# A change to a kernel

A Trainium2 kernel in raw Bass. Each change is traced through the code before it is run; then its result is given, and at the end why.

## The inputs

From the reference program:

~~~python
kernel_name = 'mk_adj_preln_d4_adj_r2_318d94'
~~~

The reference program's inputs, by name, type and shape:

~~~text
x: float32 [2048, 128]
adj: float32 [2048, 2048]
L1_gnn_W: float32 [128, 256]
L1_gnn_b: float32 [128]
L2_gnn_conv_w: float32 [7, 128, 128]
L2_gnn_conv_b: float32 [7, 128]
L2_gnn_pool_w: float32 [3, 128]
L2_gnn_bn_g: float32 [7, 128]
L2_gnn_bn_b: float32 [7, 128]
L3_gnn_weight: float32 [256, 128]
~~~

## The kernel

This version passes the check below. Parts that the changes do not touch are left out, as marked.

~~~python
import concourse.bass as bass
from concourse import mybir
from contextlib import ExitStack
F32 = mybir.dt.float32
F16 = mybir.dt.float16
BF16 = mybir.dt.bfloat16
I32 = mybir.dt.int32
U32 = mybir.dt.uint32
ALU = mybir.AluOpType
ACT = mybir.ActivationFunctionType
AX = mybir.AxisListType
P = 128
N0 = 2048
NL = [N0 >> l for l in range(4)]
TL = [n // P for n in NL]
QL = [max(1, n // 512) for n in NL]
CW = [min(512, n) for n in NL]
S = 2048.0
SY = 16.0
# ... lines 20 to 27 stand in the diff
        self.count = [0] * 8
        self.at = {}
        self.turn = {"aux": 0}
    def plan(self, stage, n, banks=None):
        for i in range(n):
            b = banks[i % len(banks)] if banks else 4 + self.turn["aux"] % 4
            if not banks:
                self.turn["aux"] += 1
            self.at[(stage, i)] = (b, self.count[b])
            self.count[b] += 1
    def bank(self, stage, i=0):
        return self.at[(stage, i)][0]
    def wait_free(self, pe, stage, i=0):
        b, nth = self.at[(stage, i)]
        if nth:
            pe.wait_ge(self.free[b], nth)
    def filled(self, ins, stage, i=0):
        ins.then_inc(self.full[self.at[(stage, i)][0]], 1)
    def wait_full(self, eng, stage, i=0):
        b, nth = self.at[(stage, i)]
        eng.wait_ge(self.full[b], nth + 1)
    def read(self, ins, stage, i=0):
        ins.then_inc(self.free[self.at[(stage, i)][0]], 1)
    def wait_read(self, eng, stage, i=0):
        b, nth = self.at[(stage, i)]
        eng.wait_ge(self.free[b], nth + 1)
class Steps:
    def __init__(self, eng, sem):
        self.eng, self.sem, self.n = eng, sem, 0
    def did(self, ins):
        ins.then_inc(self.sem, 1)
        self.n += 1
    def settle(self):
        self.eng.wait_ge(self.sem, self.n)
def graph_stack_kernel(nc, x, adj, sage_w, sage_b, conv_w, conv_b, pool_w, bn_g, bn_b, cat_w, out, debug=None):
    ctx = ExitStack()
    with ctx:
        def sb(name, shape, dt=F32):
            return ctx.enter_context(nc.sbuf_tensor(name, shape, dt))
        sems = {}
        def sem(name):
            if name not in sems:
                sems[name] = ctx.enter_context(nc.semaphore(name))
            return sems[name]
# ... lines 72 to 79 stand in the diff
        def view(base, kb, shape, dt=F32):
            size = 1
            for n in shape:
                size *= n
            words = size * (4 if dt in (F32, I32, U32) else 2) // 4
            a = base[:, int(kb * 256):int(kb * 256) + words]
            if dt != F32:
                a = a.bitcast(dt)
            if len(shape) == 2:
                a = a.rearrange("p (a b) -> p a b", a=shape[0])
            return a
        at_hi = view(big, 0, [16, N0], F16)
        at_lo = view(big, 64, [16, N0], F16)
        atp = [at_hi, at_lo]
        h_nat = view(mid, 0, [16, P])
        zT0 = view(mid, 8, [N0])
        hT = view(mid, 16, [N0])
        xh = view(mid, 24, [16, P], F16)
        xl = view(mid, 28, [16, P], F16)
# ... lines 99 to 112 stand in the diff
        sagew = view(mid, 54, [256])
        sagewT = view(mid, 53, [256])
        biased = view(mid, 50, [4, P])
# ... lines 116 to 122 stand in the diff
        res = {0: res0[:, :], 1: view(mid, 36, [NL[1]]), 2: view(mid, 50, [NL[2]])}
        dn_row = {0: view(mid, 40, [N0]), 1: view(mid, 32, [NL[1]]), 2: view(mid, 52, [NL[2]]),
# ... lines 125 to 130 left out
        bst = [view(big, 104 + 4 * s, [1024]) for s in range(2)]
        nst = [view(big, 88 + 4 * s, [1024]) for s in range(2)]
# ... lines 133 to 143 stand in the diff
            return view(big, 64, [TL[l], NL[l + 1]]), view(big, 80, [TL[l], NL[l + 1]])
        ident = sb("ident", [P, P])
        ident16 = sb("ident16", [P, P], F16)
        plus_s = sb("plus_s", [P, P], F16)
# ... lines 148 to 153 stand in the diff
        cols = sb("cols", [P, 24])
        rnorm = sb("rnorm", [P, 6])
# ... lines 156 to 163 left out
        rsum = {l: sb(f"rsum{l}", [P, TL[l], 2]) for l in (1, 2, 3)}
        bnst = sb("bnst", [P, 4, 6])
# ... lines 166 to 172 stand in the diff
        free = [sem(f"bank{b}_free") for b in range(8)]
        bk = Banks(full, free)
        accs = [0, 1, 2, 3]
# ... lines 176 to 184 left out
        bk.plan("out1", 4)
        bk.plan("hT2", 4)
# ... lines 187 to 199 stand in the diff
            bk.plan(f"selL0_{rt}", 4)
        bk.plan("selB0_0", 4)
        for c in range(8):
# ... lines 203 to 208 left out
            else:
                if c < 7:
# ... lines 211 to 216 stand in the diff
            bk.plan(f"dnrow{l}", QL[l])
            plan_gcn(l)
            if l < 3:
                plan_pool(l)
                for rt in range(TL[l + 1]):
                    bk.plan(f"selL{l}_{rt}", QL[l])
# ... lines 223 to 231 stand in the diff
        bk.plan("unet_nat", 4)
        bk.plan("prod3", 4, accs)
        bk.plan("hT3", 4)
        bk.plan("out3", 4)
        levels, down, up, convs = range(4), (1, 2), (2, 1, 0), range(7)
        signals = {
            "ln_mv": [(s, 16) for s in range(4)], "ln_std": [(s, 4) for s in range(4)],
            "ln_r": [(s, 4) for s in range(4)], "ln_h": [(s, 16) for s in range(4)],
            "x_hi": [(s, 4) for s in (1, 3)], "x_lo": [(s, 4) for s in (1, 3)],
# ... lines 241 to 255 stand in the diff
            signals[f"gs_in_{r}"] = signals[f"bs_in_{r}"] = [(l, 8 * TL[l + 1]) for l in down]
        def at(name, stage, n):
            before = 0
            for s, total in signals[name]:
                if s == stage:
                    return sem(name), before + n
                before += total
            raise KeyError((name, stage))
        def aux(stage, i=0):
            return ps[:, bk.bank(stage, i), :]
        def xin_of(g):
            return {0: hT, 1: feat1, 2: feat2, 3: feat3, 4: xin, 5: xin, 6: hT}[g]
# ... lines 268 to 271 left out
        def scratch(l):
            if l == 0:
                return srow0, cmp0, pay0, xs0
            return srow_s, cmp_s, pay_s, xs_s
        def blk(t):
            return slice((t % 4) * P, (t % 4 + 1) * P)
        def chunk_tiles(l, q):
            return range(4 * q, min(4 * q + 4, TL[l]))
        def ring_row_in(eng, it):
            eng.wait_ge(sem(f"row_in{it % 4}"), 16 * (it // 4 + 1))
        def sel_read(eng, l, c):
            if l == 1:
                bk.wait_read(eng, f"sel0_{c}_0")
                bk.wait_read(eng, f"sel0_{c}_1")
            else:
                bk.wait_read(eng, f"sel{l - 1}_{c}")
# ... lines 288 to 291 left out
        def _(sp):
# ... lines 293 to 298 left out
            for it in range(16):
                if it >= 4:
                    sp.wait_ge(sem("row_used_pe"), it - 3)
                    if it % 2:
                        sp.wait_ge(sem("rows_dve"), (it - 4) // 2 + 1)
                    else:
                        sp.wait_ge(sem("rows_act"), (it - 4) // 2 + 1)
                    sp.wait_ge(sem("colacc"), it - 3)
                sp.dma_start(ring[it % 4], adj[it * P:(it + 1) * P, :]).then_inc(sem(f"row_in{it % 4}"), 16)
# ... lines 308 to 317 stand in the diff
            bk.wait_read(sp, "adjT", 62)
            bk.wait_read(sp, "adjT", 63)
            for j in range(2):
# ... lines 321 to 331 stand in the diff
                    sel_read(sp, l, c)
                    sp.dma_start(at_dram[l][c * P:(c + 1) * P, :], aT[l][:, c, :]).then_inc(sem("aT_out"), 16)
                for rt in range(TL[l]):
                    for q in range(QL[l]):
# ... lines 336 to 347 stand in the diff
            for jt in range(0, 16, 4):
# ... lines 349 to 365 stand in the diff
            for q in range(4):
                bk.wait_read(sp, "out3", q)
                sp.dma_start(out[q * 512:(q + 1) * 512, :].rearrange("(t p) d -> p t d", p=P),
                             x_nat[:, 4 * q:4 * q + 4, :]).then_inc(sem("out"), 16)
            sp.wait_ge(sem("out"), 64)
        @block.gpsimd
        def _(pool):
            for tile in (ident[:, :], ident16[:, :], plus_s[:, :], minus_s[:, :], below):
# ... lines 374 to 379 stand in the diff
                                   (below, 1.0, ALU.is_ge)):
                nc.gpsimd.affine_select(out=tile, in_=tile, compare_op=op, fill=fill,
                                        base=0, pattern=[[-1, P]], channel_multiplier=1)\
# ... lines 383 to 389 stand in the diff
                if it >= 2:
# ... lines 391 to 394 left out
                if it:
                    pool.wait_ge(sem("colacc"), it)
                    nc.gpsimd.tensor_tensor(colacc, colacc, a, ALU.add).then_inc(sem("colacc"), 1)
                else:
                    nc.gpsimd.tensor_copy(colacc, a).then_inc(sem("colacc"), 1)
            def gather(dst, src, index, done):
# ... lines 401 to 426 stand in the diff
            def gather_l0(rt):
                if rt >= 3:
                    bk.wait_full(pool, f"selL0_{rt - 3}", 3)
                gather(g_ring[rt % 3], adj, p0(rt), sem(f"g_in{rt % 3}"))
            def gather_b0(c):
                if c >= 2:
                    bk.wait_full(pool, f"selB0_{c - 2}", 3)
                for j in range(2):
                    gather(b_ring[c % 2][j], atp_dram[j], p0(c), sem(f"b_in{c % 2}"))
# ... lines 436 to 438 left out
            gather_l0(3)
# ... lines 440 to 452 stand in the diff
                for rt in range(TL[l + 1]):
                    if rt >= 2:
                        for q in range(QL[l]):
                            bk.wait_full(pool, f"selL{l}_{rt - 2}", q)
                            bk.wait_full(pool, f"selB{l}_{rt - 2}", q)
# ... lines 458 to 471 stand in the diff
                bk.wait_full(act, stage, i)
                bk.read(nc.scalar.activation(dst, src, ACT.Copy, **kw), stage, i)
# ... lines 474 to 532 left out
            def conv(g):
# ... lines 534 to 537 left out
                for q in range(QL[l]):
                    bk.wait_full(act, f"y{g}", q)
                    ts = chunk_tiles(l, q)
                    for t in ts:
# ... lines 542 to 545 left out
                        else:
# ... lines 547 to 552 stand in the diff
                    nc.scalar.activation(z, z, ACT.Identity if g == 6 else ACT.Relu, bias=cols[:, g:g + 1])\
# ... lines 554 to 558 left out
                for q in range(QL[l]):
                    sl = slice(q * w, (q + 1) * w)
                    nc.scalar.activation(bn_out(g)[:, sl], z_of(g)[:, sl], ACT.Identity,
                                         bias=bnp[:, 5:6], scale=bnp[:, 4:5]).then_inc(sem("bn"), 1)
            def pooling(l):
                bk.wait_read(act, f"scol{l}")
                nc.scalar.activation(vals[:, 0:TL[l]], scol[:, 0:TL[l]], ACT.Tanh).then_inc(sem("vals"), 1)
                act.wait_ge(*at("vals", l, 1))
                pay = scratch(l)[2]
                for q in range(QL[l]):
                    bk.wait_full(act, f"pay{l}", q)
                    ts = chunk_tiles(l, q)
                    for t in ts:
                        ins = nc.scalar.activation(pay[:, t, 0:P], aux(f"pay{l}", q)[:, blk(t)],
# ... lines 573 to 582 stand in the diff
                    w = CW[l + 1]
                    copy_out(f"xs{l}", q, dst[:, q * w:(q + 1) * w], aux(f"xs{l}", q)[:, 0:w])
            def natural_rows(l):
                for rt in range(TL[l]):
# ... lines 587 to 589 left out
                    for q in range(QL[l]):
                        bk.wait_full(act, f"nat{l}_{rt}", q)
# ... lines 592 to 599 left out
            layernorm(2, False)
# ... lines 601 to 607 stand in the diff
                    nc.scalar.activation(sel_l[0][:, 4 * q:4 * q + 4, rt * P:(rt + 1) * P],
                                         aux(f"selL0_{rt}", q).rearrange("p (a b) -> p a b", a=4), ACT.Copy, scale=S)\
                        .then_inc(sem("sel_hi"), 1)
            def sel_b0(c):
                if c >= 3:
                    for half in range(2):
                        bk.wait_full(act, f"sel0_{c - 3}_{half}")
                for q in range(2):
# ... lines 616 to 621 stand in the diff
            for rt in range(4):
# ... lines 623 to 628 left out
            for c in range(1, 8):
# ... lines 630 to 640 stand in the diff
                dn_row_out(l, f"dnrow{l}")
# ... lines 642 to 648 stand in the diff
                            copy_out(f"selL{l}_{rt}", q, lsel(l)[0][:, 4 * q:4 * q + n, rt * P:(rt + 1) * P],
# ... lines 650 to 655 stand in the diff
                    dn_row_out(0, "dnrow0b")
# ... lines 657 to 661 left out
        def _(dve):
            own = Steps(dve, sem("dve_own"))
# ... lines 664 to 724 left out
            def add_message(q):
                bk.wait_full(dve, "msg_nat", q)
                for t in range(4 * q, 4 * q + 4):
                    ins = V.scalar_tensor_tensor(x_nat[:, t, :], aux("msg_nat", q)[:, blk(t)], csum[:, 0, t:t + 1],
# ... lines 729 to 748 left out
                V.tensor_scalar(degs[:, 2, 0:n], degs[:, 0, 0:n], 0.0, None, ALU.is_gt).then_inc(sem("deg"), 1)
                dve.wait_ge(*at("deg", l, 1))
                V.tensor_scalar(degs[:, 0, 0:n], degs[:, 0, 0:n], 1e-30, None, ALU.max).then_inc(sem("deg"), 1)
# ... lines 752 to 778 left out
            def conv(g, stage_dn):
                l, w = GL[g], CW[GL[g]]
                if l == 0:
                    for q in range(4):
                        dve.wait_ge(*at("y_hi", g, 4 * q + 4))
                        dve.wait_ge(sem("dny"), 1)
                        for t in chunk_tiles(0, q):
# ... lines 786 to 791 stand in the diff
                    sl = slice(q * w, (q + 1) * w)
# ... lines 793 to 810 left out
                V.tensor_tensor(bnp[:, 5:6], cols[:, 14 + g:15 + g], bnp[:, 6:7], ALU.subtract)\
# ... lines 812 to 818 stand in the diff
                    bk.read(V.tensor_scalar(srow[:, q * w:(q + 1) * w], ps[:, q, 0:w], rnorm[:, l:l + 1], CLAMP,
# ... lines 820 to 822 left out
                V.tensor_scalar(srow[:, 0:n], srow[:, 0:n], -CLAMP, None, ALU.max).then_inc(sem("srow"), 1)
# ... lines 824 to 831 stand in the diff
                        dve.wait_ge(*at("cmp_used", l, t - 1))
                    own.did(V.scalar_tensor_tensor(ties, srow[:, a:b], scol[:, t:t + 1], below,
                                                   ALU.is_equal, ALU.mult))
                    if a:
                        V.tensor_scalar(m[:, 0:a], srow[:, 0:a], scol[:, t:t + 1], None, ALU.is_lt)\
                            .then_inc(sem("cmp"), 1)
                    if b < n:
                        V.tensor_scalar(m[:, b:n], srow[:, b:n], scol[:, t:t + 1], None, ALU.is_le)\
                            .then_inc(sem("cmp"), 1)
                    own.settle()
                    V.scalar_tensor_tensor(m[:, a:b], srow[:, a:b], scol[:, t:t + 1], ties, ALU.is_lt, ALU.add)\
                        .then_inc(sem("cmp"), 1)
# ... lines 844 to 854 stand in the diff
                dve.wait_ge(sem(f"g_in{rt % 3}"), 16 * (rt // 3 + 1))
# ... lines 856 to 864 left out
            def sel_b0(c):
                if c >= 3:
                    for half in range(2):
                        bk.wait_full(dve, f"sel0_{c - 3}_{half}")
                for q in range(2):
# ... lines 870 to 876 stand in the diff
                sel_l0(rt)
# ... lines 878 to 887 left out
            for l in (1, 2, 3):
# ... lines 889 to 891 left out
                if l < 3:
                    pooling(l)
                    for rt in range(TL[l + 1]):
                        for q in range(QL[l]):
                            n = len(chunk_tiles(l, q))
                            bk.wait_full(dve, f"selB{l}_{rt}", q)
                            bk.read(V.tensor_copy(lsel(l)[1][:, 4 * q:4 * q + n, rt * P:(rt + 1) * P],
                                                  aux(f"selB{l}_{rt}", q)[:, 0:n * P]
# ... lines 900 to 909 stand in the diff
            def add_unet(q):
# ... lines 911 to 920 left out
        def _(pe):
            T = nc.tensor
            def transposes(stage, q, src, n):
                bk.wait_free(pe, stage, q)
                for i in range(n):
# ... lines 926 to 932 stand in the diff
            bk.filled(T.transpose(aux("setup")[:, 256:280], vec_rows, ident[0:24, 0:24]), "setup")
# ... lines 934 to 1042 left out
            def conv(g, ready, passes=None):
                l, w = GL[g], CW[GL[g]]
                for q in range(QL[l]):
                    ready(q)
                    bk.wait_free(pe, f"y{g}", q)
                    for t in chunk_tiles(l, q):
# ... lines 1049 to 1054 stand in the diff
                    return
                for q in range(QL[l]):
# ... lines 1057 to 1059 left out
                for q in range(QL[l]):
                    for k in range(TL[l]):
                        last = k == TL[l] - 1
                        if last:
                            for kk in chunk_tiles(l, q):
                                T.matmul(ps[:, q, blk(kk)], ys[:, kk, :], ident[:, :], start=False, stop=False,
                                         skip_group_check=True)
                        ins = T.matmul(ps[:, q, 0:w], ys[:, k, :], aT[l][:, k, q * w:(q + 1) * w],
# ... lines 1068 to 1074 stand in the diff
                    pe.wait_ge(*at("bn", l, q + 1))
                    bk.wait_free(pe, f"score{l}", q)
                    bk.filled(T.matmul(ps[:, q, 0:w], pool_b, res[l][:, q * w:(q + 1) * w], start=True, stop=True),
                              f"score{l}", q)
                pe.wait_ge(*at("srow", l, 1))
# ... lines 1080 to 1084 left out
                bk.wait_free(pe, f"rank{l}")
                for t in range(TL[l]):
                    pe.wait_ge(*at("cmp", l, cmps(l, t)))
                    for u in range(TL[l]):
                        ins = T.matmul(aux(f"rank{l}")[:, u:u + 1], cmp[t % 2][:, u * P:(u + 1) * P], ones_bf[:, :],
                                       start=(t == 0 and u == 0), stop=(t == TL[l] - 1 and u == TL[l] - 1),
                                       skip_group_check=True)
# ... lines 1092 to 1100 stand in the diff
                pe.wait_ge(sem("g_unit"), rt + 1)
# ... lines 1102 to 1144 left out
            for c in range(1, 8):
# ... lines 1146 to 1151 stand in the diff
                    sel_read(pe, l, c)
# ... lines 1153 to 1157 left out
                conv(l, lambda q: bk.wait_read(pe, f"xs{l - 1}", q))
# ... lines 1159 to 1171 left out
                for rt in range(TL[l + 1]):
                    for q in range(QL[l]):
                        bk.wait_read(pe, f"selL{l}_{rt}", q)
                        bk.wait_read(pe, f"selB{l}_{rt}", q)
                for c in range(TL[l + 1]):
                    bk.wait_free(pe, f"sel{l}_{c}")
                    for k in range(TL[l]):
# ... lines 1179 to 1190 stand in the diff
                         [(lambda: pe.wait_ge(sem("at_hi_back"), 64), both[:2]),
                          (lambda: pe.wait_ge(sem("at_lo_back"), 64), both[2:])])
                else:
                    conv(g + 1, lambda q: bk.wait_read(pe, f"upin{l}", q))
            to_natural("unet_nat", lambda q: pe.wait_ge(*at("bn", 6, q + 1)), zT0, 0)
# ... lines 1196 to 1216 left out
~~~

## The check

Each version is built for the chip and then run in the instruction-level simulator with its race detector on. The run must end, and the outputs must be finite and agree with the reference within bounds. A version can fail by a data race, a semaphore race, a deadlock, NaN or inf, wrong values, a read of memory that it has not written, or a refusal by the build. The simulator fills memory that was never written with NaN and refuses most reads of bytes that still belong to an earlier tile. The race detector takes semaphore waits and drains, with what follows from them, as order. Queue order serves between TensorE's matmuls and transposes, except in the row-tile case below; on another engine it does not order a compute instruction's write after an earlier compute instruction's read, whatever the distance. It also counts as data races, when nothing orders them, two engines on one PSUM bank and 32-partition quadrant, reads included; two matmuls from different row tiles of one tiling mode into one bank and quadrant; and two Pool instructions in which different Q7 cores both read or both write the same 16 partitions, the cores being counted from each operand's start partition. A wait on an engine's compute instruction covers its earlier compute instructions. Most reads of SBUF or PSUM bytes last written under another tensor's name are refused, padding included.

## Change 1, to the kernel above

~~~diff
--- before.py
+++ after.py
@@ -20,8 +20,8 @@
 LN_EPS = 1e-5
 BN_EPS = 1e-5
 CLAMP = 9.0109139
-PAY = 132
 GL = [0, 1, 2, 3, 2, 1, 0]
+RANKS_BEFORE = {3: 2, 4: 1, 5: 0}
 class Banks:
     def __init__(self, full, free):
         self.full, self.free = full, free
@@ -72,8 +72,7 @@
         atp_dram = [nc.dram_tensor(f"adjT_part{j}", [N0, N0], F16).ap() for j in range(2)]
         a_dram = {l: nc.dram_tensor(f"a{l}_rows", [NL[l], NL[l]], F32).ap() for l in (1, 2)}
         at_dram = {l: nc.dram_tensor(f"a{l}T_rows", [NL[l], NL[l]], F32).ap() for l in (1, 2)}
-        sorted_dram = [nc.dram_tensor(f"sorted{l}", [NL[l], PAY], F32).ap() for l in range(3)]
-        up_dram = [nc.dram_tensor(f"up{l}", [NL[l], P], F32).ap() for l in range(3)]
+        pay_dram = [nc.dram_tensor(f"features{l}", [NL[l], P], F32).ap() for l in range(3)]
         ps = ctx.enter_context(nc.psum_tensor("ps", [P, 8, 512], F32))
         big = sb("big", [P, 32768])
         mid = sb("mid", [P, 14336])
@@ -99,14 +98,14 @@
         aT = {1: view(mid, 0, [8, NL[1]]), 2: view(mid, 40, [4, NL[2]]), 3: view(mid, 48, [2, NL[3]])}
         junk = view(mid, 32, [N0], BF16)
         cmp0 = [view(mid, 32, [N0], BF16), view(mid, 36, [N0], BF16)]
-        iota16 = view(mid, 32, [N0], F16)
+        hot0 = [view(mid, 32, [NL[1]], F16), view(mid, 36, [NL[1]], F16)]
+        iota16 = view(mid, 8, [N0], F16)
         dblk = view(mid, 36, [2, P])
         vec_rows = view(mid, 37, [P])[0:24, :]
-        zeros = view(mid, 37.5, [P])
         sageb = view(mid, 38, [P])
         colacc = view(mid, 40, [N0])
-        xs0 = view(mid, 40, [8, PAY])
-        feat1 = view(mid, 44.25, [NL[1]])
+        xs0 = view(mid, 40, [8, P])
+        feat1 = view(mid, 44, [NL[1]])
         ties = view(mid, 48, [P])
         pool_b = view(mid, 48.5, [P])
         below = view(mid, 49, [P])
@@ -116,7 +115,7 @@
         diag = view(mid, 54, [4, P])
         catw = view(mid, 54, [2, P])
         srow0 = view(mid, 16, [N0])
-        pay0 = view(mid, 0, [16, PAY])
+        pay0 = view(mid, 0, [16, P])
         res0 = sb("res0", [P, N0])
         x_nat = sb("x_nat", [P, 16, P])
         ring = [view(mid, 8, [N0]), view(mid, 16, [N0]), view(mid, 24, [N0]), res0[:, :]]
@@ -133,11 +132,18 @@
         zTs = view(big, 112, [1024])
         ys = view(big, 116, [8, P])
         xin = view(big, 120, [1024])
-        upn = view(big, 124, [8, P])
+        up_parts = [view(big, 124 + 2 * j, [8, P], F16) for j in range(2)]
         srow_s = view(big, 64, [1024])
         cmp_s = [view(big, 68 + 2 * s, [1024], BF16) for s in range(2)]
-        pay_s = view(big, 72, [8, PAY])
-        xs_s = view(big, 80, [4, PAY])
+        hot_s = [view(big, 68 + 2 * s, [512], F16) for s in range(2)]
+        iota_s = view(big, 76, [512], F16)
+        pay_s = view(big, 120, [8, P])
+        xs_s = view(big, 116, [4, P])
+        rank_row = {0: view(mid, 50, [N0], F16), 1: view(mid, 48, [NL[1]], F16), 2: view(big, 114, [NL[2]], F16)}
+        rank_diag = view(mid, 55, [4, P], F16)
+        up_hot = {0: [view(mid, 40 + 4 * s, [N0], F16) for s in range(2)],
+                  1: [view(big, 116 + 2 * s, [NL[1]], F16) for s in range(2)],
+                  2: [view(big, 116 + 2 * s, [NL[2]], F16) for s in range(2)]}
         feat2 = view(big, 124, [NL[2]])
         feat3 = view(big, 126, [NL[3]])
         def lsel(l):
@@ -148,6 +154,8 @@
         minus_s = sb("minus_s", [P, P], F16)
         ones = sb("ones", [P, P])
         ones_bf = sb("ones_bf", [P, 1], BF16)
+        ones16 = sb("ones16", [P, P], F16)
+        index16 = sb("index16", [P, 16], F16)
         eps = sb("eps", [P, 2])
         index_col = sb("index_col", [P, 16])
         cw = sb("cw", [P, 7, P])
@@ -166,7 +174,7 @@
         bnp = sb("bnp", [P, 8])
         scol = sb("scol", [P, 16])
         vals = sb("vals", [P, 16])
-        rank = [sb(f"rank{l}", [P, TL[l]], I32) for l in range(3)]
+        rank = [sb(f"rank{l}", [P, TL[l]]) for l in range(3)]
         perm = [sb(f"perm{l}", [P, TL[l] // 2], I32) for l in range(3)]
         permf = sb("permf", [P, 8])
         full = [sem(f"bank{b}_full") for b in range(8)]
@@ -187,13 +195,15 @@
         def plan_gcn(g):
             q = QL[GL[g]]
             bk.plan(f"y{g}", q)
+            if g in RANKS_BEFORE:
+                bk.plan(f"rankrow{RANKS_BEFORE[g]}", QL[RANKS_BEFORE[g]])
             bk.plan(f"conv{g}", q, accs)
         def plan_pool(l):
             bk.plan(f"score{l}", QL[l], accs)
             bk.plan(f"scol{l}", 1)
             bk.plan(f"pay{l}", QL[l])
             bk.plan(f"rank{l}", 1)
-            bk.plan(f"xs{l}", QL[l + 1])
+            bk.plan(f"perm{l}", 1)
         plan_gcn(0)
         plan_pool(0)
         for rt in range(4):
@@ -211,6 +221,8 @@
                     bk.plan(f"selB0_{c + 1}", 4)
                 for half in range(2):
                     bk.plan(f"sel0_{c}_{half}", 1, [2 * (c % 2) + half])
+                if c == 2:
+                    bk.plan("xs0", 2)
         for l in (1, 2, 3):
             for rt in range(TL[l]):
                 bk.plan(f"nat{l}_{rt}", QL[l])
@@ -223,9 +235,10 @@
                     bk.plan(f"selB{l}_{rt}", QL[l])
                 for c in range(TL[l + 1]):
                     bk.plan(f"sel{l}_{c}", 1, [c % 4])
+                bk.plan(f"xs{l}", QL[l + 1])
         for g, l in ((3, 2), (4, 1), (5, 0)):
             bk.plan(f"upnat{l}", QL[l + 1])
-            bk.plan(f"upin{l}", QL[l])
+            bk.plan(f"upin{l}", QL[l], accs)
             if l == 0:
                 bk.plan("dnrow0b", 4)
             plan_gcn(g + 1)
@@ -241,15 +254,18 @@
             "y_hi": [(g, 16) for g in (0, 6)], "z": [(g, QL[GL[g]]) for g in convs],
             "bn_mv": [(g, 1) for g in convs], "bn_std": [(g, 1) for g in convs],
             "bn_par": [(g, 1) for g in convs], "bn": [(g, QL[GL[g]]) for g in convs],
-            "vals": [(l, 1) for l in levels], "pay_index": [(l, 1) for l in levels],
+            "vals": [(l, 1) for l in levels], "rank_diag": [(l, TL[l]) for l in up],
             "srow": [(l, 1) for l in levels], "pool_b": [(l, 1) for l in levels],
             "cmp": [(l, 3 * TL[l] - 2) for l in levels], "cmp_used": [(l, TL[l] - 1) for l in levels],
-            "perm": [(l, 1) for l in levels], "deg": [(l, 2) for l in levels],
+            "deg": [(l, 2) for l in levels],
             "deg_root": [(l, 1) for l in levels], "dn": [(l, 1) for l in levels],
             "dn_blocks": [("dnrow0", 16), ("dnrow1", 8), ("dnrow2", 4), ("dnrow3", 2), ("dnrow0b", 16)],
-            "unit": [(l, TL[l]) for l in (1, 2, 3)], "sorted": [(l, 16 * TL[l]) for l in levels],
-            "xs_in": [(l, 16) for l in levels], "aT_out": [(l, 16 * TL[l]) for l in down],
-            "up_out": [(l, 16) for l in up], "up_in": [(l, 16 * TL[l]) for l in up],
+            "unit": [(l, TL[l]) for l in (1, 2, 3)], "pay_out": [(l, 16) for l in levels],
+            "iota": [(l, 1) for l in levels], "hot": [(l, TL[l]) for l in range(3)],
+            "hot_used": [(l, TL[l] - 1) for l in range(3)],
+            "xs_in": [(l, 16 * TL[l + 1]) for l in range(3)], "aT_out": [(l, 16 * TL[l]) for l in down],
+            "up_hi": [(l, QL[l + 1]) for l in up], "up_hot": [(l, TL[l + 1]) for l in up],
+            "up_hot_used": [(l, TL[l + 1] - 1) for l in up],
         }
         for r in range(2):
             signals[f"a_out_{r}"] = [(l, 8 * TL[l]) for l in down]
@@ -308,10 +324,6 @@
                 if it == 3:
                     sp.dma_start(cw[:, :, :], conv_w.rearrange("g c o -> c g o")).then_inc(sem("w_in"), 16)
                     sp.dma_start(sageb, sage_b.partition_broadcast(P)).then_inc(sem("bias_in"), 16)
-            sp.wait_ge(sem("zeros"), 1)
-            for l in range(3):
-                for t in range(TL[l + 1], TL[l]):
-                    sp.dma_start(up_dram[l][t * P:(t + 1) * P, :], zeros).then_inc(sem("zeros_out"), 16)
             sp.wait_ge(sem("at_hi"), 64)
             bk.wait_read(sp, "adjT", 60)
             bk.wait_read(sp, "adjT", 61)
@@ -321,11 +333,11 @@
                 for jt in range(0, 16, 4):
                     sp.dma_start(atp_dram[j][jt * P:(jt + 4) * P, :].rearrange("(t p) k -> p t k", p=P),
                                  atp[j][:, jt:jt + 4, :]).then_inc(sem("at_out"), 16)
-            def sorted_in(l):
-                sp.wait_ge(*at("sorted", l, 16 * TL[l]))
-                sp.dma_start(scratch(l)[3][:, 0:TL[l + 1], :],
-                             sorted_dram[l][0:NL[l + 1], :].rearrange("(t p) d -> p t d", p=P))\
-                    .then_inc(sem("xs_in"), 16)
+            def pay_out(l):
+                for q in range(QL[l]):
+                    bk.wait_read(sp, f"pay{l}", q)
+                sp.dma_start(pay_dram[l].rearrange("(t p) d -> p t d", p=P), scratch(l)[2][:, 0:TL[l], :])\
+                    .then_inc(sem("pay_out"), 16)
             def rows_out(l):
                 for c in range(TL[l]):
                     sp.wait_ge(*at("unit", l, c + 1))
@@ -336,12 +348,11 @@
                         bk.wait_read(sp, f"nat{l}_{rt}", q)
                     sp.dma_start(a_dram[l][rt * P:(rt + 1) * P, :], nst[rt % 2][:, 0:NL[l]])\
                         .then_inc(sem(f"a_out_{rt % 2}"), 16)
-            def up_out(l):
-                for q in range(QL[l + 1]):
-                    bk.wait_read(sp, f"upnat{l}", q)
-                sp.dma_start(up_dram[l][0:NL[l + 1], :].rearrange("(t p) d -> p t d", p=P),
-                             upn[:, 0:TL[l + 1], :]).then_inc(sem("up_out"), 16)
-            sorted_in(0)
+            def at_lo_in(jt):
+                sp.dma_start(at_lo[:, jt:jt + 4, :],
+                             atp_dram[1][jt * P:(jt + 4) * P, :].rearrange("(t p) k -> p t k", p=P))\
+                    .then_inc(sem("at_lo_back"), 16)
+            pay_out(0)
             rows_out(1)
             for half in range(2):
                 bk.wait_full(sp, f"sel0_7_{half}")
@@ -349,17 +360,16 @@
                 sp.dma_start(at_hi[:, jt:jt + 4, :],
                              atp_dram[0][jt * P:(jt + 4) * P, :].rearrange("(t p) k -> p t k", p=P))\
                     .then_inc(sem("at_hi_back"), 16)
-            sorted_in(1)
+            pay_out(1)
             rows_out(2)
-            sorted_in(2)
-            up_out(2)
-            up_out(1)
-            up_out(0)
-            sp.wait_ge(*at("up_out", 0, 16))
-            for jt in range(0, 16, 4):
-                sp.dma_start(at_lo[:, jt:jt + 4, :],
-                             atp_dram[1][jt * P:(jt + 4) * P, :].rearrange("(t p) k -> p t k", p=P))\
-                    .then_inc(sem("at_lo_back"), 16)
+            pay_out(2)
+            for c in range(TL[3]):
+                bk.wait_full(sp, f"sel2_{c}")
+                bk.wait_read(sp, f"nat3_{c}")
+            for jt in range(0, 12, 4):
+                at_lo_in(jt)
+            bk.wait_full(sp, "upin0", 3)
+            at_lo_in(12)
             for q in range(4):
                 bk.wait_full(sp, "dnrow0b", q)
             sp.dma_start(catw, cat_w.rearrange("(a c) o -> c a o", a=2)).then_inc(sem("catw_in"), 16)
@@ -374,6 +384,7 @@
                 nc.gpsimd.memset(tile, 0.0).then_inc(sem("cleared"), 1)
             nc.gpsimd.memset(ones[:, :], 1.0).then_inc(sem("ones"), 1)
             nc.gpsimd.memset(ones_bf[:, :], 1.0).then_inc(sem("ones"), 1)
+            nc.gpsimd.memset(ones16[:, :], 1.0).then_inc(sem("ones"), 1)
             pool.wait_ge(sem("cleared"), 5)
             for tile, fill, op in ((ident[:, :], 1.0, ALU.not_equal), (ident16[:, :], 1.0, ALU.not_equal),
                                    (plus_s[:, :], S, ALU.not_equal), (minus_s[:, :], -S, ALU.not_equal),
@@ -383,7 +394,8 @@
                     .then_inc(sem("consts"), 1)
             nc.gpsimd.iota(index_col[:, :], pattern=[[P, 16]], base=0, channel_multiplier=1,
                            allow_small_or_imprecise_dtypes=True).then_inc(sem("index_col"), 1)
-            nc.gpsimd.memset(zeros, 0.0).then_inc(sem("zeros"), 1)
+            nc.gpsimd.iota(index16[:, :], pattern=[[P, 16]], base=0, channel_multiplier=1,
+                           allow_small_or_imprecise_dtypes=True).then_inc(sem("index_col"), 1)
             pool.wait_ge(sem("consts"), 5)
             for it in range(16):
                 ring_row_in(pool, it)
@@ -401,26 +413,20 @@
                 nc.gpsimd.indirect_dma_start(
                     out=dst, out_offset=None, in_=src,
                     in_offset=bass.IndirectOffsetOnAxis(index, 0)).then_inc(done, 16)
-            def scatter(l):
-                pool.wait_ge(*at("pay_index", l, 1))
-                for q in range(QL[l]):
-                    bk.wait_read(pool, f"pay{l}", q)
-                bk.wait_read(pool, f"rank{l}")
-                for t in range(TL[l]):
-                    nc.gpsimd.indirect_dma_start(
-                        out=sorted_dram[l],
-                        out_offset=bass.IndirectOffsetOnAxis(rank[l][:, t:t + 1].bitcast(U32), 0),
-                        in_=scratch(l)[2][:, t, :], in_offset=None).then_inc(sem("sorted"), 16)
+            def gather_features(l):
+                pool.wait_ge(*at("pay_out", l, 16))
+                for t in range(TL[l + 1]):
+                    gather(scratch(l)[3][:, t, :], pay_dram[l], perm[l][:, t:t + 1].bitcast(U32), sem("xs_in"))
             def unit_diag(l, c):
                 sel_read(pool, l, c)
                 b = aT[l][:, c, c * P:(c + 1) * P]
                 nc.gpsimd.affine_select(out=b, in_=b, compare_op=ALU.not_equal, fill=1.0,
                                         base=0, pattern=[[-1, P]], channel_multiplier=1)\
                     .then_inc(sem("unit"), 1)
-            scatter(0)
+            pool.wait_ge(*at("bn", 0, 4))
             nc.gpsimd.iota(iota16, pattern=[[1, N0]], base=0, channel_multiplier=0,
-                           allow_small_or_imprecise_dtypes=True).then_inc(sem("iota16"), 1)
-            pool.wait_ge(*at("perm", 0, 1))
+                           allow_small_or_imprecise_dtypes=True).then_inc(sem("iota"), 1)
+            bk.wait_read(pool, "perm0")
             pool.wait_ge(sem("at_out"), 128)
             def p0(c):
                 return perm[0][:, c:c + 1].bitcast(U32)
@@ -440,13 +446,17 @@
             gather_b0(1)
             for rt in range(4, 8):
                 gather_l0(rt)
+            gather_features(0)
             for c in range(8):
                 if c + 2 < 8:
                     gather_b0(c + 2)
                 unit_diag(1, c)
             for l in (1, 2):
-                scatter(l)
-                pool.wait_ge(*at("perm", l, 1))
+                for c in range(TL[l]):
+                    sel_read(pool, l, c)
+                nc.gpsimd.iota(iota_s, pattern=[[1, 512]], base=0, channel_multiplier=0,
+                               allow_small_or_imprecise_dtypes=True).then_inc(sem("iota"), 1)
+                bk.wait_read(pool, f"perm{l}")
                 pool.wait_ge(*at("aT_out", l, 16 * TL[l]))
                 for r in range(2):
                     pool.wait_ge(*at(f"a_out_{r}", l, 16 * TL[l] // 2))
@@ -458,14 +468,9 @@
                     pl = perm[l][:, rt:rt + 1].bitcast(U32)
                     gather(gst[rt % 2][:, 0:NL[l]], a_dram[l], pl, sem(f"gs_in_{rt % 2}"))
                     gather(bst[rt % 2][:, 0:NL[l]], at_dram[l], pl, sem(f"bs_in_{rt % 2}"))
+                gather_features(l)
                 for c in range(TL[l + 1]):
                     unit_diag(l + 1, c)
-            pool.wait_ge(sem("zeros_out"), 16 * (8 + 4 + 2))
-            for l in (2, 1, 0):
-                pool.wait_ge(*at("up_out", l, 16))
-                for t in range(TL[l]):
-                    gather(h_nat[:, t, :] if l == 0 else upn[:, t, :], up_dram[l],
-                           rank[l][:, t:t + 1].bitcast(U32), sem("up_in"))
         @block.scalar
         def _(act):
             def copy_out(stage, i, dst, src, **kw):
@@ -547,6 +552,11 @@
                             ins = nc.scalar.activation(ys[:, t, :], src, ACT.Copy, scale=dn[l][:, t:t + 1])
                             if t == ts[-1]:
                                 bk.read(ins, f"y{g}", q)
+                if g in RANKS_BEFORE:
+                    up = RANKS_BEFORE[g]
+                    for q in range(QL[up]):
+                        copy_out(f"rankrow{up}", q, rank_row[up][:, q * CW[up]:(q + 1) * CW[up]],
+                                 aux(f"rankrow{up}", q)[:, 0:CW[up]])
                 for q in range(QL[l]):
                     bk.wait_read(act, f"conv{g}", q)
                     z = z_of(g)[:, q * w:(q + 1) * w]
@@ -573,10 +583,6 @@
                                                    ACT.Copy, scale=vals[:, t:t + 1])
                         if t == ts[-1]:
                             bk.read(ins, f"pay{l}", q)
-                act.wait_ge(sem("index_col"), 1)
-                nc.scalar.activation(pay[:, 0:TL[l], P:PAY],
-                                     index_col[:, 0:TL[l]].unsqueeze(2).to_broadcast([P, TL[l], PAY - P]), ACT.Copy)\
-                    .then_inc(sem("pay_index"), 1)
             def kept_features(l):
                 dst = {0: feat1, 1: feat2, 2: feat3}[l]
                 for q in range(QL[l + 1]):
@@ -601,7 +607,6 @@
             hT_out("hT2")
             conv(0)
             pooling(0)
-            kept_features(0)
             def sel_l0(rt):
                 for q in range(4):
                     bk.wait_full(act, f"selL0_{rt}", q)
@@ -616,6 +621,8 @@
                     copy_out(f"selB0_{c}", q, sel_b[c % 3][0][:, 8 * q:8 * q + 8, :].rearrange("p a b -> p (a b)"),
                              aux(f"selB0_{c}", q).bitcast(F16))
             def sel0_out(c):
+                if c == 0:
+                    act.wait_ge(*at("pay_out", 0, 16))
                 for half in range(2):
                     copy_out(f"sel0_{c}_{half}", 0, aT[1][:, c, half * 512:(half + 1) * 512],
                              ps[:, bk.bank(f"sel0_{c}_{half}"), :], scale=1.0 / (S * S))
@@ -630,11 +637,15 @@
                 if c < 7:
                     sel_b0(c + 1)
                 sel0_out(c)
+                if c == 2:
+                    kept_features(0)
             def up_natural(l):
                 for q in range(QL[l + 1]):
                     n = len(chunk_tiles(l + 1, q))
-                    copy_out(f"upnat{l}", q, upn[:, 4 * q:4 * q + n, :].rearrange("p a b -> p (a b)"),
-                             aux(f"upnat{l}", q)[:, 0:n * P])
+                    bk.wait_full(act, f"upnat{l}", q)
+                    nc.scalar.activation(up_parts[0][:, 4 * q:4 * q + n, :].rearrange("p a b -> p (a b)"),
+                                         aux(f"upnat{l}", q)[:, 0:n * P], ACT.Copy, scale=SY)\
+                        .then_inc(sem("up_hi"), 1)
             for l in (1, 2, 3):
                 natural_rows(l)
                 degree_root(l)
@@ -642,7 +653,6 @@
                 conv(l)
                 if l < 3:
                     pooling(l)
-                    kept_features(l)
                     for rt in range(TL[l + 1]):
                         for q in range(QL[l]):
                             n = len(chunk_tiles(l, q))
@@ -650,6 +660,7 @@
                                      aux(f"selL{l}_{rt}", q)[:, 0:n * P].rearrange("p (a b) -> p a b", a=n))
                     for c in range(TL[l + 1]):
                         copy_out(f"sel{l}_{c}", 0, aT[l + 1][:, c, :], ps[:, c % 4, 0:NL[l + 1]])
+                    kept_features(l)
             for g, l in ((3, 2), (4, 1), (5, 0)):
                 up_natural(l)
                 if l == 0:
@@ -786,6 +797,14 @@
                             ins = V.scalar_tensor_tensor(xl[:, t, :], aux(f"y{g}", q)[:, blk(t)], dny[:, t:t + 1],
                                                          xh[:, t, :], ALU.mult, ALU.subtract)
                         bk.read(ins, f"y{g}", q)
+                if g in RANKS_BEFORE:
+                    up = RANKS_BEFORE[g]
+                    for q in range(QL[up]):
+                        if q:
+                            bk.wait_full(dve, f"rankrow{up}", q - 1)
+                        for t in chunk_tiles(up, q):
+                            V.tensor_scalar(rank_diag[:, t % 4, :], ident16[:, :], rank[up][:, t:t + 1], None,
+                                            ALU.mult).then_inc(sem("rank_diag"), 1)
                 def scaled(q):
                     bk.wait_read(dve, stage_dn, q)
                     bk.wait_full(dve, f"conv{g}", q)
@@ -812,7 +831,7 @@
                     .then_inc(sem("bn_par"), 1)
             def pooling(l):
                 n, w = NL[l], CW[l]
-                srow, cmp, _, xs = scratch(l)
+                srow, cmp = scratch(l)[0:2]
                 V.tensor_scalar(pool_b, ones[:, :], cols[:, 21 + l:22 + l], None, ALU.mult).then_inc(sem("pool_b"), 1)
                 for q in range(QL[l]):
                     bk.wait_full(dve, f"score{l}", q)
@@ -824,8 +843,7 @@
                 bk.wait_full(dve, f"scol{l}")
                 bk.read(V.tensor_copy(scol[:, 0:TL[l]], aux(f"scol{l}")[:, 0:TL[l]]), f"scol{l}")
                 bk.wait_read(dve, f"scol{l}")
-                if l == 0:
-                    dve.wait_ge(sem("zeros_out"), 16 * 14)
+                dve.wait_ge(sem("index_col"), 2)
                 for t in range(TL[l]):
                     m, a, b = cmp[t % 2], t * P, (t + 1) * P
                     if t >= 2:
@@ -844,11 +862,19 @@
                     dve.wait_ge(*at("cmp", l, cmps(l, t)))
                 bk.wait_full(dve, f"rank{l}")
                 bk.read(V.tensor_copy(rank[l][:, :], aux(f"rank{l}")[:, 0:TL[l]]), f"rank{l}")
-                dve.wait_ge(*at("xs_in", l, 16))
-                k = TL[l + 1]
+                bk.wait_read(dve, f"rank{l}")
+                dve.wait_ge(*at("iota", l, 1))
+                iota, hot = (iota16, hot0) if l == 0 else (iota_s, hot_s)
+                k = NL[l + 1]
+                for t in range(TL[l]):
+                    if t >= 2:
+                        dve.wait_ge(*at("hot_used", l, t - 1))
+                    V.tensor_scalar(hot[t % 2][:, 0:k], iota[:, 0:k], rank[l][:, t:t + 1], None, ALU.is_equal)\
+                        .then_inc(sem("hot"), 1)
+                bk.wait_full(dve, f"perm{l}")
                 if l == 0:
-                    own.did(V.tensor_copy(permf[:, 0:k], xs[:, 0:k, P]))
-                V.tensor_copy(perm[l][:, :], xs[:, 0:k, P]).then_inc(sem("perm"), 1)
+                    own.did(V.tensor_copy(permf[:, :], aux("perm0")[:, 0:8]))
+                bk.read(V.tensor_copy(perm[l][:, :], aux(f"perm{l}")[:, 0:TL[l + 1]]), f"perm{l}")
             conv(0, "dnrow0")
             pooling(0)
             def sel_l0(rt):
@@ -870,7 +896,6 @@
                     bk.wait_full(dve, f"selB0_{c}", 2 + q)
                     bk.read(V.tensor_copy(sel_b[c % 3][1][:, 8 * q:8 * q + 8, :].rearrange("p a b -> p (a b)"),
                                           aux(f"selB0_{c}", 2 + q).bitcast(F16)), f"selB0_{c}", 2 + q)
-            dve.wait_ge(sem("iota16"), 1)
             own.settle()
             sel_l0(0)
             for rt in range(1, 4):
@@ -900,10 +925,25 @@
                                                   .rearrange("p (a b) -> p a b", a=n)), f"selB{l}_{rt}", q)
             for g, l in ((3, 2), (4, 1), (5, 0)):
                 for q in range(QL[l]):
+                    bk.wait_read(dve, f"rankrow{l}", q)
+                hot = up_hot[l]
+                for r in range(TL[l + 1]):
+                    if r >= 2:
+                        dve.wait_ge(*at("up_hot_used", l, r - 1))
+                    V.tensor_scalar(hot[r % 2], rank_row[l], index_col[:, r:r + 1], None, ALU.is_equal)\
+                        .then_inc(sem("up_hot"), 1)
+                    if r == min(1, TL[l + 1] - 1):
+                        for q in range(QL[l + 1]):
+                            n = len(chunk_tiles(l + 1, q))
+                            hi, lo = [part[:, 4 * q:4 * q + n, :].rearrange("p a b -> p (a b)") for part in up_parts]
+                            dve.wait_ge(*at("up_hi", l, q + 1))
+                            bk.read(V.scalar_tensor_tensor(lo, aux(f"upnat{l}", q)[:, 0:n * P], SY, hi,
+                                                           ALU.mult, ALU.subtract), f"upnat{l}", q)
+                for q in range(QL[l]):
                     bk.wait_full(dve, f"upin{l}", q)
                     sl = slice(q * CW[l], (q + 1) * CW[l])
-                    bk.read(V.tensor_tensor(xin_of(g + 1)[:, sl], aux(f"upin{l}", q)[:, 0:CW[l]], res[l][:, sl],
-                                            ALU.add), f"upin{l}", q)
+                    bk.read(V.scalar_tensor_tensor(xin_of(g + 1)[:, sl], ps[:, q, 0:CW[l]], 1.0 / SY,
+                                                   res[l][:, sl], ALU.mult, ALU.add), f"upin{l}", q)
                 if l == 0:
                     dn_blocks(0, "dnrow0b")
                 conv(g + 1, "dnrow0b" if l == 0 else f"dnrow{l}")
@@ -926,7 +966,7 @@
                     ins = T.transpose(aux(stage, q)[:, i * P:(i + 1) * P], src(i), ident[:, :])
                 bk.filled(ins, stage, q)
             pe.wait_ge(sem("consts"), 5)
-            pe.wait_ge(sem("ones"), 2)
+            pe.wait_ge(sem("ones"), 3)
             pe.wait_ge(sem("vec_in"), 80)
             T.transpose(aux("setup")[:, 0:128], sagew[:, 0:128], ident[:, :])
             T.transpose(aux("setup")[:, 128:256], sagew[:, 128:256], ident[:, :])
@@ -1049,6 +1089,15 @@
                         ins = T.matmul(aux(f"y{g}", q)[:, blk(t)], xin_of(g)[:, t * P:(t + 1) * P], cw[:, g, :],
                                        start=True, stop=True)
                     bk.filled(ins, f"y{g}", q)
+                if g in RANKS_BEFORE:
+                    up = RANKS_BEFORE[g]
+                    for q in range(QL[up]):
+                        ts = chunk_tiles(up, q)
+                        pe.wait_ge(*at("rank_diag", up, ts[-1] + 1))
+                        bk.wait_free(pe, f"rankrow{up}", q)
+                        bk.filled(T.matmul(aux(f"rankrow{up}", q)[:, 0:CW[up]], ones16[:, :],
+                                           rank_diag[:, 0:len(ts), :].rearrange("p a b -> p (a b)"),
+                                           start=True, stop=True), f"rankrow{up}", q)
                 if l == 0:
                     product(f"conv{g}", lambda c: bk.wait_read(pe, f"y{g}", c), plus_s,
                             passes or [(lambda: None, both)])
@@ -1068,7 +1117,7 @@
                                        start=(k == 0), stop=last, skip_group_check=True)
                     bk.filled(ins, f"conv{g}", q)
             def pooling(l):
-                srow, cmp, _, xs = scratch(l)
+                srow, cmp = scratch(l)[0:2]
                 w = CW[l]
                 pe.wait_ge(*at("pool_b", l, 1))
                 for q in range(QL[l]):
@@ -1092,9 +1141,22 @@
                     if t < TL[l] - 1:
                         ins.then_inc(sem("cmp_used"), 1)
                 bk.filled(ins, f"rank{l}")
-                pe.wait_ge(*at("xs_in", l, 16))
+                hot = hot0 if l == 0 else hot_s
+                pe.wait_ge(sem("index_col"), 2)
+                bk.wait_free(pe, f"perm{l}")
+                for t in range(TL[l]):
+                    pe.wait_ge(*at("hot", l, t + 1))
+                    for u in range(TL[l + 1]):
+                        ins = T.matmul(aux(f"perm{l}")[:, u:u + 1], hot[t % 2][:, u * P:(u + 1) * P],
+                                       index16[:, t:t + 1], start=(t == 0 and u == 0),
+                                       stop=(t == TL[l] - 1 and u == TL[l + 1] - 1), skip_group_check=True)
+                    if t < TL[l] - 1:
+                        ins.then_inc(sem("hot_used"), 1)
+                bk.filled(ins, f"perm{l}")
+            def features_transposed(l):
+                pe.wait_ge(*at("xs_in", l, 16 * TL[l + 1]))
                 for q in range(QL[l + 1]):
-                    transposes(f"xs{l}", q, lambda i: xs[:, 4 * q + i, 0:P], len(chunk_tiles(l + 1, q)))
+                    transposes(f"xs{l}", q, lambda i: scratch(l)[3][:, 4 * q + i, :], len(chunk_tiles(l + 1, q)))
             conv(0, lambda q: bk.wait_read(pe, "hT2", q))
             pooling(0)
             def sel_l0(rt):
@@ -1146,6 +1208,8 @@
                 if c < 7:
                     sel_b0(c + 1)
                 sel_product(c, [0, 1])
+                if c == 2:
+                    features_transposed(0)
             for l in (1, 2, 3):
                 for c in range(TL[l]):
                     pe.wait_ge(*at("unit", l, c + 1))
@@ -1179,12 +1243,25 @@
                         ins = T.matmul(ps[:, c % 4, 0:NL[l + 1]], csel[:, k, c * P:(c + 1) * P], rsel[:, k, :],
                                        start=(k == 0), stop=(k == TL[l] - 1))
                     bk.filled(ins, f"sel{l}_{c}")
+                features_transposed(l)
             for g, l in ((3, 2), (4, 1), (5, 0)):
                 to_natural(f"upnat{l}", lambda q: pe.wait_ge(*at("bn", g, q + 1)), bn_out(g), l + 1)
-                pe.wait_ge(*at("up_in", l, 16 * TL[l]))
-                un = h_nat if l == 0 else upn
-                for q in range(QL[l]):
-                    transposes(f"upin{l}", q, lambda i: un[:, 4 * q + i, :], len(chunk_tiles(l, q)))
+                for q in range(QL[l + 1]):
+                    bk.wait_read(pe, f"upnat{l}", q)
+                for q in range(QL[l]):
+                    bk.wait_free(pe, f"upin{l}", q)
+                for r in range(TL[l + 1]):
+                    pe.wait_ge(*at("up_hot", l, r + 1))
+                    for q in range(QL[l]):
+                        for j in range(2):
+                            ins = T.matmul(ps[:, q, 0:CW[l]], up_parts[j][:, r, :],
+                                           up_hot[l][r % 2][:, q * CW[l]:(q + 1) * CW[l]],
+                                           start=(r == 0 and j == 0), stop=(r == TL[l + 1] - 1 and j == 1),
+                                           skip_group_check=True)
+                        if r == TL[l + 1] - 1:
+                            bk.filled(ins, f"upin{l}", q)
+                    if r < TL[l + 1] - 1:
+                        ins.then_inc(sem("up_hot_used"), 1)
                 if l == 0:
                     repeat_dn(0, "dnrow0b")
                     conv(6, lambda q: bk.wait_read(pe, "upin0", q),
~~~

### Trace

1. Hunks in order.
- `PAY` goes; `RANKS_BEFORE = {3: 2, 4: 1, 5: 0}` arrives.
- `sorted_dram`, `up_dram` become `pay_dram`.
- Views: `iota16` at mid 8-12, `hot0` 32-34 and 36-38, `xs0` 40-44, `feat1` 44-48, `pay0` 0-8; `up_parts` big 124-128, `hot_s`, `iota_s` 76-77, `pay_s` 120-124, `xs_s` 116-118, `rank_row`, `rank_diag` mid 55-56, `up_hot`.
- New `ones16`, `index16`; `rank` turns F32.
- Bank plans: `rankrow`, `perm`, moved `xs`, `upin` on accs.
- Signals renamed and resized.
- SP: zero fill and sorted/up traffic go; `pay_out` and an earlier `at_lo` reload come.
- Pool: scatters and up gathers go; iotas and `gather_features` come.
- ScalarE: `rankrow` copies, `up_hi`, moved `kept_features`, a `pay_out` wait.
- VectorE: `rank_diag`, `hot`, `up_hot`, the low part. TensorE: matching matmuls.

2. Inverse permutation, level 0. VectorE copies rank, `bk.wait_read(dve, f"rank{l}")`, waits `iota` 1, and writes `hot[t % 2]` as iota equal to rank. Trips 0 and 1 are free; t=2 waits `hot_used` 1; t=15 waits 14. TensorE increments for t=0..14, total 15, matching `TL[l] - 1`. Output column u sums index over tokens whose rank is u*128+m. Only (0,0) has start: by the Trainium skill's PSUM page, the other columns find cleared bits and overwrite first, then add. Indices up to 2047 are exact in fp16, so `perm` is exact.

3. Does `hot0` overwrite a `cmp0` still in use? It follows `bk.wait_full(dve, f"rank{l}")`, which covers TensorE's reads, and the preceding `cmp` wait covers VectorE's own writes. Closed.

4. `iota16` at mid 8 lies on `zT0` and later on `aT[1]` row c=2 (8-12). Pool waits `at("bn", 0, 4)`, after the normalisation has read z. The write of `aT[1]` c=2 waits `sel0_2` full. Unit insertion reading iota precedes `g_unit`, which TensorE waits for. The placement of rt 4..7 is in omitted lines, but Pool gathers rt 4..7 before the c loop, and product 2 needs all right-hand columns. Nothing printed opens a race.

5. `pay0` (0-8) against `aT[1]` c=0,1: the DMA reads pay0, and `act.wait_ge(*at("pay_out", 0, 16))` at c==0 precedes both writes. Pool also waits that semaphore before gathering from DRAM. `xs_in` is 16*8=128 at level 0, waited for in full.

6. Plan order against issue order at level 0: at c==2 the plan gives selB0_3, sel0_2, xs0. TensorE runs `sel_b0(c + 1)`, `sel_product`, `features_transposed(0)`; ScalarE runs the same. Levels 1 and 2 place `xs` after `sel` in plan, TensorE and ScalarE. Counts agree. Could the wait lock? Pool issues `gather_features(0)` before its c loop, and SP has `pay_out(0)` before `rows_out(1)`. No cycle.

7. Levels 1 and 2. `iota_s` at 76 overlaps `lsel`. Pool first waits every `sel_read`, so the previous selection's operands have been read. The next `lsel` writes come through perm, gather, transpose and copy, after VectorE's hot reads. `xs_s` at 116 lies on `ys`: conv l has ended before pay, pay_out, gather; the next `ys` follows the transposed reads. `pay_s` at 120 is rewritten at level 2 only after level 1's pay_out, gather and transposes.

8. Rank rows. VectorE writes `rank_diag[:, t % 4]`; for q>0 it waits `rankrow` q-1 full, so four slots suffice; TensorE waits 4, 8, 12, 16 at level 0. ones16ᵀ times the diagonal gives each rank on all partitions; 2047 is exact in fp16. Both operands are F16, N=512, one bank.

9. `rank_diag` (55-56) overlaps `diag` (54-56). Does conv(3) overwrite a diagonal that TensorE is still reading, since the `dnrow3` wait comes later in `scaled`? `("dnrow3", 2)` means two blocks; the printed four-block view puts blocks 0 and 1 at 54-55. The indexing itself is omitted, as is `dn_row[3]`'s place; nothing printed shows contact. For convs 4 and 5 no new diagonal is built first; `dnrow0b` comes after `rankrow0` was read.

10. Other rank places. `rank_row[2]` at big 114-115: conv 3's z needs 112-113. `rank_row[1]` at mid 48-50 replaces `aT[3]`, last used in conv 3. `rank_row[0]` at 50-54 replaces `res[2]` and `dn_row[2]`; conv 5's `rank_diag` increments follow VectorE's reads of both.

11. Upward path. ScalarE writes hi = SY*x and increments `up_hi`; VectorE waits it, reads the same PSUM bank once ScalarE is finished, writes lo, then releases the bank. No bank conflict. VectorE produces hot r=0, r=1, then lo, before r=2 waits `up_hot_used`. TensorE waits `upnat` reads before r=0, so no lock. For l=0 r runs 0..7, used total 7; for l=2 r is 0, 1. Accumulation starts once per bank at r=0, j=0; `filled` lands only at the last r, `up_hot_used` only before it. The product is features by nodes, with zeros for dropped nodes; 1/SY undoes the scale.

12. `up_hot[0]` at mid 40-48 lies on `aT[2]`, finished in conv 4, and on `dn_row[0]`, rewritten only after `dnrow0b` is full, behind the upin matmuls on TensorE. `up_hot[1]`/`[2]` on `ys`: VectorE has waited for the conv to fill; the next `ys` write follows `y`, hence upin.

13. Reload of `at_lo`: jt 0, 4, 8 fill big 64-112. SP waits `sel2` full and `nat3` read, which covers `lsel`, staging and `nst`; later printed buffers start at 112. jt=12 fills 112-128 only after upin0's last fill, so `up_parts`, z, ys and xin are done with. Total 64 as awaited.

14. Constants: `ones` is waited for at 3, `index_col` at 2 on both readers, so `ones16` and `index16` are written first. The removed zero fill takes both its waits along. SBUF grows by 288 bytes; omitted allocations prevent an exact sum.

15. Forecast: every count and printed overlap closes. The riskiest access is `rank_diag` over `diag` in conv(3), closed by `("dnrow3", 2)` as far as printed lines go; omitted views leave some risk. A pass is expected.

Verdict before the run: it passes the check (chance of passing: 76 in 100).

### Result

The version passed the check.

## Why change 1 passed

A near version deadlocked:

~~~text
DeadlockException: Deadlock detected!
simulate(): machine quiescent with 29 timeline(s) still parked — deadlock:
  core 0 I-132: parked on SemWait { wait: SyncWait { sync_type: semaphore, id: 131, ant_name: Some("unit"), wait_mode: sem_ge_imm, wait_value: Some(1), wait_reg: None }, receive_overhead_ns: 0 }
  core 0 I-2044: parked on SemWait { wait: SyncWait { sync_type: semaphore, id: 147, ant_name: Some("g_in0"), wait_mode: sem_ge_imm, wait_value: Some(16), wait_reg: None }, receive_overhead_ns: 7 }
[cut]
~~~

From that version to this one:

~~~diff
--- before.py
+++ after.py
@@ -258,5 +258,5 @@
             "srow": [(l, 1) for l in levels], "pool_b": [(l, 1) for l in levels],
             "cmp": [(l, 3 * TL[l] - 2) for l in levels], "cmp_used": [(l, TL[l] - 1) for l in levels],
-            "perm": [(l, 1) for l in levels], "deg": [(l, 2) for l in levels],
+            "deg": [(l, 2) for l in levels],
             "deg_root": [(l, 1) for l in levels], "dn": [(l, 1) for l in levels],
             "dn_blocks": [("dnrow0", 16), ("dnrow1", 8), ("dnrow2", 4), ("dnrow3", 2), ("dnrow0b", 16)],
@@ -427,5 +427,5 @@
             nc.gpsimd.iota(iota16, pattern=[[1, N0]], base=0, channel_multiplier=0,
                            allow_small_or_imprecise_dtypes=True).then_inc(sem("iota"), 1)
-            pool.wait_ge(*at("perm", 0, 1))
+            bk.wait_read(pool, "perm0")
             pool.wait_ge(sem("at_out"), 128)
             def p0(c):
@@ -457,5 +457,5 @@
                 nc.gpsimd.iota(iota_s, pattern=[[1, 512]], base=0, channel_multiplier=0,
                                allow_small_or_imprecise_dtypes=True).then_inc(sem("iota"), 1)
-                pool.wait_ge(*at("perm", l, 1))
+                bk.wait_read(pool, f"perm{l}")
                 pool.wait_ge(*at("aT_out", l, 16 * TL[l]))
                 for r in range(2):
~~~

The change replaces VectorE's old copy ending `.then_inc(sem("perm"), 1)` with `bk.read(V.tensor_copy(perm[l][:, :], aux(f"perm{l}")[:, 0:TL[l + 1]]), f"perm{l}")`. That copy now increments only the bank's `free` semaphore. Pool needs `perm` before any indirect gather, so it must wait on what the copy really raises. `bk.wait_read(pool, "perm0")` does this: it waits `nth + 1` on the same bank, and the level 1 and 2 line `bk.wait_read(pool, f"perm{l}")` does the same.

The near version kept `pool.wait_ge(*at("perm", 0, 1))`. No printed line of the changed code increments `sem("perm")`, so Pool stops before its first gather. The message fits. `g_in0` waiting for 16 is the arrival of `gather_l0(0)`, issued after that wait. `unit` waiting for 1 is the insertion by `unit_diag(1, c)`, later still on Pool. I-132 is likely SP in `rows_out(1)`, and I-2044 likely VectorE's wait in `sel_l0`. Pool's own parked wait is in the cut part of the message. The later wait on `at("perm", l, 1)` would block alike; that was not reached.

The deciding rule comes from the code: a wait needs an instruction that increments the semaphore it names.

On a chip. No chip run of this version is shown, and a pass in the simulator leaves that open.

The trace in hindsight. The forecast was right. Steps 2 and 6 came nearest: step 2 followed VectorE and TensorE up to an exact `perm`, and step 6 asked about a lock, but neither quoted Pool's `bk.wait_read(pool, "perm0")` or matched it to the increment in `bk.read`, which is the line the near version lacked. The counts 15 and 7, the `xs_in` total of 128 and the 288 bytes recount correctly. Steps 4, 9 and 14 rested partly on left-out lines: where rt 4 to 7 are placed, the diagonal's block indexing, and the other allocations. The pass settles those doubts for the simulator's check.

To carry over. When a change moves a copy's completion from a named semaphore to a bank's `free` semaphore, list every engine that waited on the old name and match each remaining wait to a printed increment.
